# A change to a kernel

A Trainium2 kernel in Tile for eight cores. Each change is traced through the code before it is run; then its result is given, and at the end why.

## The inputs

From the reference program:

~~~python
kernel_name = 'mk_seq_postln_d1_jaxref_r4_e660eb'
~~~

The reference program's inputs, by name, type and shape, before any split over the cores:

~~~text
L0_attn_x: bfloat16 [4, 1024, 256]
L0_attn_norm_scale: bfloat16 [256]
L0_attn_w_in: bfloat16 [256, 1024]
L0_attn_conv_w: bfloat16 [4, 1, 512]
L0_attn_conv_b: bfloat16 [512]
L0_attn_A_log: bfloat16 [512, 16]
L0_attn_D: bfloat16 [512]
L0_attn_w_xproj: bfloat16 [512, 48]
L0_attn_w_dt: bfloat16 [16, 512]
L0_attn_b_dt: bfloat16 [512]
L0_attn_w_out: bfloat16 [512, 256]
L0_ffn_norm_weight: bfloat16 [256]
L0_ffn_router_w: bfloat16 [8, 256]
L0_ffn_sw1: bfloat16 [256, 1024]
L0_ffn_sb1: bfloat16 [1024]
L0_ffn_sw2: bfloat16 [1024, 256]
L0_ffn_sb2: bfloat16 [256]
L0_ffn_ew1: bfloat16 [8, 256, 1024]
L0_ffn_eb1: bfloat16 [8, 1024]
L0_ffn_ew2: bfloat16 [8, 1024, 256]
L0_ffn_eb2: bfloat16 [8, 256]
~~~

## The kernel

This version passes the check below.

~~~python
import contextlib
import concourse.tile as tile
import concourse.bass as bass
from concourse import mybir
from concourse.kernels.custom_comms.mesh import (
    tile_mesh_allgather_device,
    tile_mesh_alltoall_device,
)
BF = mybir.dt.bfloat16
F32 = mybir.dt.float32
FR = mybir.dt.float32r
A = mybir.AluOpType
F = mybir.ActivationFunctionType
AX = mybir.AxisListType
GROUPS = [list(range(8))]
T = 256
NCH = 4
NB = T // 128
EARLY = [8, 0, 1, 2, 3, 4]
LATE = [5, 6, 7]
EORDER = [8, 0, 1, 2, 3, 4, 5, 6, 7]
def input_shard_spec():
    return {
        "L0_attn_A_log": ("core_a", None),
        "L0_attn_D": ("core_a",),
        "L0_attn_b_dt": ("core_a",),
        "L0_attn_w_dt": (None, "core_a"),
    }
def kernel(tc, ins, outs):
    nc = tc.nc
    V, S, G, PE = nc.vector, nc.scalar, nc.gpsimd, nc.tensor
    P = lambda n: ins["L0_attn_" + n].ap()
    Q = lambda n: ins["L0_ffn_" + n].ap()
    out = outs[0]
    pid = nc.sync.partition_id()
    b = nc.sync.snap(pid % 4)
    h = nc.sync.snap(pid // 4)
    hoff = nc.sync.snap(h * 256)
    ooff = nc.sync.snap(256 - h * 256)
    with contextlib.ExitStack() as st:
        pool = lambda name, bufs, **k: st.enter_context(tc.tile_pool(name=name, bufs=bufs, **k))
        cst = pool("cst", 1)
        dram = pool("dram", 2, space=bass.MemoryType.DRAM)
        ps = pool("ps", 1, space=bass.MemoryType.PSUM)
        sb = pool("sb", 2)
        frcm = tc.tile_pool(name="frp", bufs=1)
        frp = frcm.__enter__()
        st.enter_context(tc.manual_schedule(engines={mybir.EngineType.Activation, mybir.EngineType.SP}))
        W = lambda shape: ps.tile(shape, F32, name="w", tag="w", bufs=5)
        dma = nc.sync.dma_start
        col = lambda ap: ap.rearrange("(k p) -> p k", p=128)
        x_sb = frp.tile([128, 8, 256], BF, name="x_sb")
        xv = P("x")[bass.ds(b, 1), :, :].rearrange("o (n p) d -> p (o n) d", p=128)
        dma(out=x_sb[:, 0:2, :], in_=xv[:, 0:2, :])
        w_in = P("w_in").rearrange("(k p) c -> p k c", p=128)
        win_sb = frp.tile([128, 2, 768], BF, name="win_sb")
        dma(out=win_sb[:, :, 0:256], in_=w_in[:, :, bass.ds(hoff, 256)])
        cw = P("conv_w").rearrange("k o c -> o k c")
        cwb = frp.tile([128, 4, 512], BF, name="cwb")
        dma(out=cwb[:, :, 0:256], in_=cw[:, :, bass.ds(hoff, 256)].broadcast_to([128, 4, 256]))
        dma(out=win_sb[:, :, 256:512], in_=w_in[:, :, bass.ds(ooff, 256)])
        dma(out=cwb[:, :, 256:512], in_=cw[:, :, bass.ds(ooff, 256)].broadcast_to([128, 4, 256]))
        ns_bf = frp.tile([128, 2], BF, name="ns_bf")
        dma(out=ns_bf[:], in_=col(P("norm_scale")))
        cb_bf = frp.tile([128, 4], BF, name="cb_bf")
        dma(out=cb_bf[:, 0:2], in_=col(P("conv_b")[bass.ds(hoff, 256)]))
        dma(out=cb_bf[:, 2:4], in_=col(P("conv_b")[bass.ds(ooff, 256)]))
        wx_bf = frp.tile([128, 4, 48], BF, name="wx_bf")
        wxp = P("w_xproj")
        dma(out=wx_bf[:, 0:2, :], in_=wxp[bass.ds(hoff, 256), :].rearrange("(k p) n -> p k n", p=128))
        dma(out=wx_bf[:, 2:4, :], in_=wxp[bass.ds(ooff, 256), :].rearrange("(k p) n -> p k n", p=128))
        wdt_bf = frp.tile([16, 256], BF, name="wdt_bf")
        dma(out=wdt_bf[:], in_=P("w_dt"))
        bdt_bf = frp.tile([128, 2], BF, name="bdt_bf")
        dma(out=bdt_bf[:], in_=col(P("b_dt")))
        alog_bf = frp.tile([128, 2, 16], BF, name="alog_bf")
        dma(out=alog_bf[:], in_=P("A_log").rearrange("(k p) n -> p k n", p=128))
        d_bf = frp.tile([128, 2], BF, name="d_bf")
        dma(out=d_bf[:], in_=col(P("D")))
        dma(out=win_sb[:, :, 512:768], in_=w_in[:, :, bass.ds(nc.sync.snap(hoff + 512), 256)])
        dma(out=x_sb[:, 2:8, :], in_=xv[:, 2:8, :])
        identf = cst.tile([128, 128], F32, name="identf")
        G.memset(identf[:], 1.0)
        G.affine_select(out=identf[:], in_=identf[:], compare_op=A.is_equal, fill=0.0, base=0, pattern=[[-1, 128]], channel_multiplier=1)
        ident = cst.tile([128, 128], FR, name="ident")
        V.tensor_copy(ident[:], identf[:])
        neghalf = cst.tile([128, 8], F32, name="neghalf")
        G.memset(neghalf[:], -0.5)
        iota8 = cst.tile([128, 8], F32, name="iota8")
        G.iota(iota8[:], pattern=[[1, 8]], base=0, channel_multiplier=0, allow_small_or_imprecise_dtypes=True)
        zero = cst.tile([128, 8], F32, name="zero")
        G.memset(zero[:], 0.0)
        def f32of(src, shape, name, eng=G, dt=F32):
            t = cst.tile(shape, dt, name=name)
            eng.tensor_copy(t[:], src[:])
            return t
        hnT = frp.tile([128, 2, 3 + 1024], FR, name="hnT")
        for k in range(2):
            G.tensor_copy(hnT[:, k, 0:3], zero[:, 0:3])
        ss = cst.tile([128, 8], F32, name="ss")
        rr = cst.tile([128, 8], F32, name="rr")
        ns = cst.tile([128, 2], F32, name="ns")
        V.tensor_copy(ns[:], ns_bf[:])
        def rms_stat(j0, j1):
            n = j1 - j0
            sq = frp.tile([128, n, 256], F32, name="sqf", bufs=1)
            V.tensor_tensor(sq[:], x_sb[:, j0:j1, :], x_sb[:, j0:j1, :], A.mult)
            V.reduce_sum(ss[:, j0:j1], sq[:], axis=AX.X)
            G.tensor_scalar(ss[:, j0:j1], ss[:, j0:j1], 1.0 / 256, 1e-5, A.mult, A.add)
            G.tensor_tensor(rr[:, j0:j1], ss[:, j0:j1], neghalf[:, 0:n], A.pow)
        def rms_apply(i, act):
            hn = frp.tile([128, 256], FR, name="hn", bufs=2)
            V.tensor_scalar(hn[:], x_sb[:, i, :], rr[:, i : i + 1], None, A.mult)
            pt = W([128, 2, 128])
            for k in range(2):
                PE.matmul(pt[:, k, :], hn[:, 128 * k : 128 * k + 128], ident[:], start=True, stop=True)
            for k in range(2):
                o = hnT[:, k, 3 + 128 * i : 3 + 128 * i + 128]
                if act:
                    S.activation(o, pt[:, k, :], F.Copy, scale=ns[:, k : k + 1])
                else:
                    V.tensor_scalar(o, pt[:, k, :], ns[:, k : k + 1], None, A.mult)
        rms_stat(0, 2)
        wk = frp.tile([128, 2, 4, 512], FR, name="wk")
        for hh in range(2):
            for k in range(2):
                sl = slice(256 * hh, 256 * hh + 256)
                for tp in range(2):
                    eng = V if k == 0 else G
                    tsl = slice(2 * tp, 2 * tp + 2)
                    eng.tensor_tensor(wk[:, k, tsl, sl], win_sb[:, k, None, sl].broadcast_to([128, 2, 256]), cwb[:, tsl, sl], A.mult)
        rms_apply(0, True)
        rms_apply(1, True)
        cb = f32of(cb_bf, [128, 4], "cb", V)
        wx = f32of(wx_bf, [128, 4, 48], "wx", V, dt=FR)
        wdt = f32of(wdt_bf, [16, 256], "wdt", V, dt=FR)
        bdt = f32of(bdt_bf, [128, 2], "bdt", V)
        an = cst.tile([128, 2, 16], F32, name="an")
        S.activation(an[:], alog_bf[:], F.Exp)
        V.tensor_scalar(an[:], an[:], -1.0, None, A.mult)
        df = f32of(d_bf, [128, 2], "df")
        diagD = cst.tile([128, 2, 128], FR, name="diagD")
        for k in range(2):
            G.tensor_scalar(diagD[:, k, :], identf[:], df[:, k : k + 1], 1.0, A.mult, A.mult)
        wres = frp.tile([128, 2, 256], FR, name="wres")
        G.tensor_copy(wres[:], win_sb[:, :, 512:768])
        carry = [[cst.tile([128, 16], F32, name=f"carry{p}{g}") for g in range(2)] for p in range(2)]
        L = {"w": {}}
        def load_expert(e, pl):
            t1 = pl.tile([128, 2, 1024], BF, name=f"w1_{e}", bufs=1)
            s1 = Q("sw1") if e == 8 else Q("ew1")[e]
            dma(out=t1[:], in_=s1.rearrange("(k p) n -> p k n", p=128))
            t2 = pl.tile([128, 8, 256], BF, name=f"w2_{e}", bufs=1)
            s2 = Q("sw2") if e == 8 else Q("ew2")[e]
            dma(out=t2[:], in_=s2.rearrange("(k p) n -> p k n", p=128))
            L["w"][e] = (t1, t2)
        ch = {j: {} for j in range(NCH)}
        def conv(j):
            c = ch[j]
            t0 = j * T
            xs = sb.tile([128, 2, T], FR, name="xs", bufs=3)
            xo = frp.tile([128, 2, T], FR, name="xo", bufs=3)
            for g in range(4):
                pc = W([128, T])
                i = 0
                for k in range(2):
                    for tap in range(4):
                        PE.matmul(pc[:], wk[:, k, tap, 128 * g : 128 * g + 128], hnT[:, k, t0 + tap : t0 + tap + T], start=i == 0, stop=i == 7)
                        i += 1
                S.activation((xs if g < 2 else xo)[:, g % 2, :], pc[:], F.Silu, bias=cb[:, g : g + 1])
            c["xs"], c["xo"] = xs, xo
        def convres(j):
            c = ch[j]
            t0 = j * T
            res = sb.tile([128, 2, T], F32, name="res", bufs=4)
            pc = W([128, 2, T])
            for g in range(2):
                for k in range(2):
                    PE.matmul(pc[:, g, :], wres[:, k, 128 * g : 128 * g + 128], hnT[:, k, t0 + 3 : t0 + 3 + T], start=k == 0, stop=k == 1)
            S.activation(res[:], pc[:], F.Silu)
            c["res"] = res
        def proj(j):
            c = ch[j]
            xg = lambda g: (c["xs"] if g < 2 else c["xo"])[:, g % 2, :]
            pp = W([48, T])
            for g in range(4):
                PE.matmul(pp[:], wx[:, g, :], xg(g), start=g == 0, stop=g == 3)
            pr = sb.tile([48, T], FR, name="pr", bufs=3)
            V.tensor_copy(pr[:], pp[:])
            pb = W([128, NB, 16])
            for tb in range(NB):
                for g in range(4):
                    PE.matmul(pb[:, tb, :], xg(g)[:, 128 * tb : 128 * tb + 128], wx[:, g, 16:32], start=g == 0, stop=g == 3)
            bT = sb.tile([128, NB, 16], F32, name="bT", bufs=4)
            V.tensor_copy(bT[:], pb[:])
            cd = dram.tile([16, T], F32, name="cd", bufs=4)
            dma(out=cd[:], in_=pr[32:48, :].bitcast(F32))
            c["pr"], c["bT"], c["cd"] = pr, bT, cd
        def delta(j):
            c = ch[j]
            pd = W([128, 2, T])
            for g in range(2):
                PE.matmul(pd[:, g, :], wdt[:, 128 * g : 128 * g + 128], c["pr"][0:16, :], start=True, stop=True)
            dl = sb.tile([128, 2, T], F32, name="dl", bufs=4)
            for g in range(2):
                S.activation(dl[:, g, :], pd[:, g, :], F.Softplus, bias=bdt[:, g : g + 1])
            c["dl"] = dl
        def ufront(j):
            c = ch[j]
            u = sb.tile([128, 2, T], FR, name="u", bufs=1)
            V.tensor_tensor(u[:], c["dl"][:], c["xs"][:].bitcast(F32), A.mult)
            uT = sb.tile([128, NB, 2, 128], FR, name="uT", bufs=2)
            pu = W([128, NB, 2, 128])
            for tb in range(NB):
                for g in range(2):
                    PE.matmul(pu[:, tb, g, :], u[:, g, 128 * tb : 128 * tb + 128], ident[:], start=True, stop=True)
            S.activation(uT[:], pu[:], F.Copy)
            c["uT"] = uT
        def mkdiag(j, n0):
            c = ch[j]
            r = []
            for tb in range(NB):
                dg = sb.tile([128, 4, 128], FR, name="dg", bufs=6)
                eng = V if j == 0 else G
                eng.tensor_tensor(dg[:], identf[:, None, :].broadcast_to([128, 4, 128]), c["bT"][:, tb, n0 : n0 + 4, None].broadcast_to([128, 4, 128]), A.mult)
                r.append(dg)
            c["dg", n0] = r
        def bcast(j, n0):
            t = sb.tile([128, 4, T], F32, name="cbc", bufs=3)
            dma(out=t[:], in_=ch[j]["cd"][n0 : n0 + 4, :][None].broadcast_to([128, 4, T]))
            ch[j]["cb", n0] = t
        NQ = 8 * NCH
        qd = lambda s: (s // 8, 4 * ((s % 8) // 2), s % 2)
        def q_exp(s):
            j, n0, g = qd(s)
            c = ch[j]
            for n in range(n0, n0 + 4):
                a = sb.tile([128, T], F32, name="a", bufs=10)
                S.activation(a[:], c["dl"][:, g, :], F.Exp, scale=an[:, g, n : n + 1])
                c["a", g, n] = a
        def q_ub(s):
            j, n0, g = qd(s)
            c = ch[j]
            if g == 0 and n0 == 0:
                c["y"] = ps.tile([128, 2, T], F32, name="y", tag="y", bufs=1)
                c["os"] = sb.tile([128, 8, 2, T // 8], FR, name="osend", bufs=1)
            ubs = []
            for m in range(2):
                ub = ps.tile([128, 2, T], F32, name="ub", tag="ub", bufs=2)
                for tb in range(NB):
                    PE.matmul(ub[:, :, 128 * tb : 128 * tb + 128], c["uT"][:, tb, g, :], c["dg", n0][tb][:, 2 * m : 2 * m + 2, :], start=True, stop=True)
                ubs.append(ub)
            c["ub"] = ubs
        def q_scan(s):
            j, n0, g = qd(s)
            c = ch[j]
            ht = sb.tile([128, 4, T], F32, name="ht", bufs=2)
            for n in range(4):
                init = 0.0 if j == 0 else carry[(j - 1) % 2][g][:, n0 + n : n0 + n + 1]
                V.tensor_tensor_scan(ht[:, n, :], c["a", g, n0 + n][:], c["ub"][n // 2][:, n % 2, :], init, A.mult, A.add)
            if j < NCH - 1:
                V.tensor_copy(carry[j % 2][g][:, n0 : n0 + 4], ht[:, :, T - 1])
            hc = sb.tile([128, 4, T], FR, name="hc", bufs=2)
            G.tensor_tensor(hc[:], ht[:], c["cb", n0][:], A.mult)
            c["hc", n0, g] = hc
        def q_sum(s):
            j, n0, g = qd(s)
            c = ch[j]
            if n0 == 0:
                PE.matmul(c["y"][:, g, :], diagD[:, g, :], c["xs"][:, g, :], start=g == 0, stop=False, skip_group_check=True)
            hc = c["hc", n0, g]
            for n in range(4):
                PE.matmul(c["y"][:, g, :], ident[:], hc[:, n, :], start=False, stop=n0 + n == 15, skip_group_check=True)
            if n0 == 12:
                V.tensor_tensor(
                    c["os"][:, :, g, :],
                    c["y"][:, g, :].rearrange("p (s i) -> p s i", s=8),
                    c["res"][:, g, :].rearrange("p (s i) -> p s i", s=8),
                    A.mult,
                )
                if g == 1:
                    recv = sb.tile([128, 2, 8, T // 8], FR, name="recv", bufs=1)
                    tile_mesh_alltoall_device(tc, recv[:], c["os"][:], "R p S g i -> S p g R i", replica_groups=GROUPS)
                    push_ffn(j, recv, s)
        def layernorm(src, dst, eps):
            lt = L["late"]
            stt = lt.tile([128, 6], F32, name="bst")
            V.bn_stats(stt[:], src[:])
            mv = lt.tile([128, 2], F32, name="bmv")
            V.bn_aggr(mv[:], stt[:])
            ve = lt.tile([128, 1], F32, name="bve")
            G.tensor_scalar(ve[:], mv[:, 1:2], 1.0, eps, A.mult, A.add)
            rs = lt.tile([128, 1], F32, name="brs")
            G.tensor_tensor(rs[:], ve[:], neghalf[:, 0:1], A.pow)
            V.tensor_scalar(dst[:], src[:], mv[:, 0:1], rs[:], A.subtract, A.mult)
        def ffn_a(s, j, recv):
            lt = L["late"]
            po = W([128, 256])
            rv = recv[:].rearrange("p g (h b) i -> p h g (b i)", h=2)
            for hh in range(2):
                for g in range(2):
                    PE.matmul(po[:], rv[:, hh, g, :], wout[:, 2 * hh + g, :], start=hh + g == 0, stop=hh + g == 2)
            y1 = lt.tile([128, 256], F32, name="y1")
            V.scalar_tensor_tensor(y1[:], x_own[:, j, :], 2.0, po[:], A.mult, A.add)
            x1 = lt.tile([128, 256], F32, name="x1")
            layernorm(y1, x1, 1e-5)
            sq = lt.tile([128, 256], F32, name="sq", bufs=1)
            V.tensor_tensor(sq[:], x1[:], x1[:], A.mult)
            sv = lt.tile([128, 1], F32, name="sv")
            V.reduce_sum(sv[:], sq[:], axis=AX.X)
            sv2 = lt.tile([128, 1], F32, name="sv2")
            G.tensor_scalar(sv2[:], sv[:], 1.0 / 256, 1e-8, A.mult, A.add)
            rs = lt.tile([128, 1], F32, name="rs2")
            G.tensor_tensor(rs[:], sv2[:], neghalf[:, 0:1], A.pow)
            nm = lt.tile([128, 256], FR, name="nm", bufs=1)
            V.tensor_scalar(nm[:], x1[:], rs[:], None, A.mult)
            s["nm"], s["x1"] = nm, x1
        def ffn_b(s):
            lt = L["late"]
            pt = W([128, 2, 128])
            for k in range(2):
                PE.matmul(pt[:, k, :], s["nm"][:, 128 * k : 128 * k + 128], ident[:], start=True, stop=True)
            nmr = lt.tile([128, 2, 128], FR, name="nmr", bufs=1)
            nmb = lt.tile([128, 2, 128], BF, name="nmb")
            for k in range(2):
                S.activation(nmr[:, k, :], pt[:, k, :], F.Copy, scale=nw[:, k : k + 1])
            G.tensor_copy(nmb[:], nmr[:].bitcast(F32))
            pl = W([128, 8])
            for k in range(2):
                PE.matmul(pl[:], nmr[:, k, :], rw[:, k, :], start=k == 0, stop=k == 1)
            lg = lt.tile([128, 8], F32, name="lg")
            V.tensor_scalar(lg[:], pl[:], -1.0, 85.0, A.mult, A.min)
            s["nmb"], s["lg"] = nmb, lg
        def ffn_c(s):
            lt = L["late"]
            ex = lt.tile([128, 8], F32, name="ex")
            S.activation(ex[:], s["lg"][:], F.Exp)
            pr1 = lt.tile([128, 8], F32, name="pr1")
            V.tensor_scalar(pr1[:], ex[:], 1.0, None, A.add)
            prb = lt.tile([128, 8], F32, name="prb")
            V.reciprocal(prb[:], pr1[:])
            m8 = lt.tile([128, 8], F32, name="m8")
            i8 = lt.tile([128, 8], mybir.dt.uint32, name="i8")
            V.max(m8[:], prb[:])
            V.max_index(i8[:], m8[:], prb[:])
            i8f = lt.tile([128, 2], F32, name="i8f")
            V.tensor_copy(i8f[:], i8[:, 0:2])
            dn = lt.tile([128, 1], F32, name="dn")
            V.tensor_scalar(dn[:], m8[:, 0:1], m8[:, 1:2], 1e-6, A.add, A.add)
            rd = lt.tile([128, 1], F32, name="rd")
            V.reciprocal(rd[:], dn[:])
            mk = lt.tile([128, 8], F32, name="mk")
            V.tensor_scalar(mk[:], iota8[:], i8f[:, 0:1], None, A.is_equal)
            mk2 = lt.tile([128, 8], F32, name="mk2")
            V.scalar_tensor_tensor(mk2[:], iota8[:], i8f[:, 1:2], mk[:], A.is_equal, A.add)
            wg = lt.tile([128, 9], F32, name="wg")
            V.scalar_tensor_tensor(wg[:, 0:8], prb[:], rd[:], mk2[:], A.mult, A.mult)
            V.memset(wg[:, 8:9], 1.0)
            wgr = lt.tile([128, 10], FR, name="wgr")
            V.tensor_copy(wgr[:, 0:9], wg[:])
            pw = W([9, 128])
            PE.matmul(pw[:], wgr[:, 0:9], ident[:], start=True, stop=True)
            wT = lt.tile([9, 128], BF, name="wT")
            V.tensor_copy(wT[:], pw[:])
            pb2 = W([128, 256])
            PE.matmul(pb2[:], wT[:], b2_bf[:], start=True, stop=True)
            acc = lt.tile([128, 256], F32, name="acc", bufs=2)
            V.tensor_tensor(acc[:], s["x1"][:], pb2[:], A.add)
            s["wg"], s["acc"] = wg, acc
        def ffn_e1(s, e):
            nmb = s["nmb"]
            w1 = L["w"][e][0]
            hT = L["late"].tile([128, 8, 128], BF, name="hT", bufs=2)
            be = 0 if e == 8 else 1 + e
            for m0 in range(0, 8, 4):
                ph = W([128, 4, 128])
                for m in range(m0, m0 + 4):
                    for k in range(2):
                        PE.matmul(ph[:, m - m0, :], w1[:, k, 128 * m : 128 * m + 128], nmb[:, k, :], start=k == 0, stop=k == 1)
                for m in range(m0, m0 + 4):
                    if m == 7:
                        V.tensor_scalar(hT[:, m, :], ph[:, m - m0, :], b1[:, be, m : m + 1], 0.0, A.add, A.max)
                    else:
                        S.activation(hT[:, m, :], ph[:, m - m0, :], F.Relu, bias=b1[:, be, m : m + 1])
            s["hT", e] = hT
        def ffn_e2(s, e):
            hT = s["hT", e]
            w2 = L["w"][e][1]
            po = W([128, 256])
            for m in range(8):
                PE.matmul(po[:], hT[:, m, :], w2[:, m, :], start=m == 0, stop=m == 7)
            acc2 = L["late"].tile([128, 256], F32, name="acc", bufs=2)
            V.scalar_tensor_tensor(acc2[:], po[:], s["wg"][:, e : e + 1], s["acc"][:], A.mult, A.add)
            s["acc"] = acc2
        def ffn_end(s, j):
            lt = L["late"]
            ob = lt.tile([128, 256], BF, name="ob")
            layernorm(s["acc"], ob, 1e-5)
            every = lt.tile([128, 8, 256], BF, name="every", bufs=1)
            tile_mesh_allgather_device(tc, every[:], ob[:], "R P F -> S P R F", replica_groups=GROUPS)
            i = T // 8
            for bb in range(4):
                dma(out=out[bb, T * j : T * j + T, :].rearrange("(r i) d -> i r d", r=8), in_=every[i * bb : i * bb + i, :, :])
        fifo = []
        def drain(now, maxn):
            n = 0
            while fifo and fifo[0][0] <= now and n < maxn:
                n += fifo.pop(0)[1]() or 0
        def push_ffn(j, recv, now):
            s = {}
            f = lambda t, fn, cost: fifo.append((t, lambda: (fn(), cost)[1]))
            f(now + 2, lambda: ffn_a(s, j, recv), 0)
            f(now + 3, lambda: ffn_b(s), 0)
            f(now + 4, lambda: ffn_c(s), 0)
            for i, e in enumerate(EORDER):
                def step(e=e, i=i):
                    ffn_e1(s, e)
                    if i:
                        ffn_e2(s, EORDER[i - 1])
                f(now + 4, step, 1)
            f(now + 4, lambda: ffn_e2(s, EORDER[-1]), 0)
            f(now + 4, lambda: ffn_end(s, j), 0)
        def late_loads():
            nonlocal x_own, wout, nw, rw, b1, b2_bf
            wout_bf = frp.tile([128, 4, 256], BF, name="wout_bf")
            dma(out=wout_bf[:], in_=P("w_out").rearrange("(k p) d -> p k d", p=128))
            x_own = cst.tile([128, NCH, 256], BF, name="x_own")
            for bb in range(4):
                dma(
                    out=x_own[32 * bb : 32 * bb + 32, :, :],
                    in_=P("x")[bb].rearrange("(j r i) d -> r i j d", j=NCH, r=8)[bass.ds(pid, 1)].rearrange("o i j d -> (o i) j d"),
                )
            nw_bf = frp.tile([128, 2], BF, name="nw_bf")
            dma(out=nw_bf[:], in_=col(Q("norm_weight")))
            rw_bf = frp.tile([128, 2, 8], BF, name="rw_bf")
            for k in range(2):
                dma(out=rw_bf[:, k, :], in_=Q("router_w")[:, 128 * k : 128 * k + 128].rearrange("e p -> p e"))
            b1_bf = frp.tile([128, 9, 8], BF, name="b1_bf")
            dma(out=b1_bf[:, 0, :], in_=Q("sb1").rearrange("(m p) -> p m", p=128))
            for e in range(8):
                dma(out=b1_bf[:, 1 + e, :], in_=Q("eb1")[e].rearrange("(m p) -> p m", p=128))
            b2_bf = cst.tile([9, 256], BF, name="b2_bf")
            dma(out=b2_bf[0:8, :], in_=Q("eb2"))
            dma(out=b2_bf[8:9, :], in_=Q("sb2")[None, :])
            wout = f32of(wout_bf, [128, 4, 256], "wout", dt=FR)
            nw = f32of(nw_bf, [128, 2], "nw")
            rw = f32of(rw_bf, [128, 2, 8], "rw", dt=FR)
            b1 = f32of(b1_bf, [128, 9, 8], "b1")
        x_own = wout = nw = rw = b1 = b2_bf = None
        conv(0)
        proj(0)
        convres(0)
        delta(0)
        ufront(0)
        mkdiag(0, 0)
        for n0 in (0, 4):
            bcast(0, n0)
        mkdiag(0, 4)
        q_ub(0)
        q_exp(0)
        q_exp(1)
        rms_stat(2, 8)
        for i in range(2, 8):
            rms_apply(i, False)
        late_loads()
        def phase_b():
            for j in range(1, NCH):
                conv(j)
                convres(j)
            for j in range(1, NCH):
                proj(j)
                delta(j)
            ufront(1)
            frcm.__exit__(None, None, None)
            L["late"] = st.enter_context(tc.tile_pool(name="late", bufs=2, reuse_waits="tile"))
        for s in range(NQ):
            j, n0, g = qd(s)
            if s + 2 < NQ:
                j2, n2, g2 = qd(s + 2)
                if g2 == 0 and n2 >= 4 or (g2 == 0 and n2 == 0):
                    if (j2, n2) not in ((0, 0), (0, 4)):
                        bcast(j2, n2)
                        mkdiag(j2, n2)
                q_exp(s + 2)
            q_scan(s)
            if s + 1 < NQ:
                q_ub(s + 1)
            if s >= 1:
                q_sum(s - 1)
            if s == 1:
                phase_b()
            if s >= 8 and s % 8 == 3 and j + 1 < NCH:
                ufront(j + 1)
            if 1 <= s <= 6:
                load_expert(EARLY[s - 1], cst)
            if 7 <= s <= 9:
                load_expert(LATE[s - 7], L["late"])
            drain(s, 2 if len(fifo) > 8 else 1)
        q_sum(NQ - 1)
        drain(10000, 10000)
~~~

## The check

Each version is built for the chip and then run in the instruction-level simulator with its race detector on. The run must end, and the outputs must be finite and agree with the reference within bounds. A version can fail by a data race, a semaphore race, a deadlock, NaN or inf, wrong values, a read of memory that it has not written, or a refusal by the build. The simulator fills memory that was never written with NaN and refuses most reads of bytes that still belong to an earlier tile. Tile gives a tile its slot at its first write; tiles of one tag take their slots in the order in which the code first writes them, while other ready work may be reordered; a deadlock over slots is found when the kernel is built.

## Change 1, to the kernel above

~~~diff
--- before.py
+++ after.py
@@ -16,8 +16,8 @@
 T = 256
 NCH = 4
 NB = T // 128
-EARLY = [8, 0, 1, 2, 3, 4]
-LATE = [5, 6, 7]
+EARLY = [8, 0, 1, 2, 3]
+LATE = [4, 5, 6, 7]
 EORDER = [8, 0, 1, 2, 3, 4, 5, 6, 7]
 def input_shard_spec():
     return {
@@ -52,6 +52,8 @@
         x_sb = frp.tile([128, 8, 256], BF, name="x_sb")
         xv = P("x")[bass.ds(b, 1), :, :].rearrange("o (n p) d -> p (o n) d", p=128)
         dma(out=x_sb[:, 0:2, :], in_=xv[:, 0:2, :])
+        ns_bf = frp.tile([128, 2], BF, name="ns_bf")
+        dma(out=ns_bf[:], in_=col(P("norm_scale")))
         w_in = P("w_in").rearrange("(k p) c -> p k c", p=128)
         win_sb = frp.tile([128, 2, 768], BF, name="win_sb")
         dma(out=win_sb[:, :, 0:256], in_=w_in[:, :, bass.ds(hoff, 256)])
@@ -60,8 +62,6 @@
         dma(out=cwb[:, :, 0:256], in_=cw[:, :, bass.ds(hoff, 256)].broadcast_to([128, 4, 256]))
         dma(out=win_sb[:, :, 256:512], in_=w_in[:, :, bass.ds(ooff, 256)])
         dma(out=cwb[:, :, 256:512], in_=cw[:, :, bass.ds(ooff, 256)].broadcast_to([128, 4, 256]))
-        ns_bf = frp.tile([128, 2], BF, name="ns_bf")
-        dma(out=ns_bf[:], in_=col(P("norm_scale")))
         cb_bf = frp.tile([128, 4], BF, name="cb_bf")
         dma(out=cb_bf[:, 0:2], in_=col(P("conv_b")[bass.ds(hoff, 256)]))
         dma(out=cb_bf[:, 2:4], in_=col(P("conv_b")[bass.ds(ooff, 256)]))
@@ -77,8 +77,8 @@
         dma(out=alog_bf[:], in_=P("A_log").rearrange("(k p) n -> p k n", p=128))
         d_bf = frp.tile([128, 2], BF, name="d_bf")
         dma(out=d_bf[:], in_=col(P("D")))
+        dma(out=x_sb[:, 2:8, :], in_=xv[:, 2:8, :])
         dma(out=win_sb[:, :, 512:768], in_=w_in[:, :, bass.ds(nc.sync.snap(hoff + 512), 256)])
-        dma(out=x_sb[:, 2:8, :], in_=xv[:, 2:8, :])
         identf = cst.tile([128, 128], F32, name="identf")
         G.memset(identf[:], 1.0)
         G.affine_select(out=identf[:], in_=identf[:], compare_op=A.is_equal, fill=0.0, base=0, pattern=[[-1, 128]], channel_multiplier=1)
@@ -103,34 +103,43 @@
         V.tensor_copy(ns[:], ns_bf[:])
         def rms_stat(j0, j1):
             n = j1 - j0
-            sq = frp.tile([128, n, 256], F32, name="sqf", bufs=1)
-            V.tensor_tensor(sq[:], x_sb[:, j0:j1, :], x_sb[:, j0:j1, :], A.mult)
-            V.reduce_sum(ss[:, j0:j1], sq[:], axis=AX.X)
+            for i in range(j0, j1):
+                junk = frp.tile([128, 256], BF, name="junk", bufs=2)
+                S.activation(junk[:], x_sb[:, i, :], F.Square, accum_out=ss[:, i : i + 1])
             G.tensor_scalar(ss[:, j0:j1], ss[:, j0:j1], 1.0 / 256, 1e-5, A.mult, A.add)
             G.tensor_tensor(rr[:, j0:j1], ss[:, j0:j1], neghalf[:, 0:n], A.pow)
-        def rms_apply(i, act):
-            hn = frp.tile([128, 256], FR, name="hn", bufs=2)
-            V.tensor_scalar(hn[:], x_sb[:, i, :], rr[:, i : i + 1], None, A.mult)
-            pt = W([128, 2, 128])
-            for k in range(2):
-                PE.matmul(pt[:, k, :], hn[:, 128 * k : 128 * k + 128], ident[:], start=True, stop=True)
-            for k in range(2):
-                o = hnT[:, k, 3 + 128 * i : 3 + 128 * i + 128]
-                if act:
-                    S.activation(o, pt[:, k, :], F.Copy, scale=ns[:, k : k + 1])
-                else:
-                    V.tensor_scalar(o, pt[:, k, :], ns[:, k : k + 1], None, A.mult)
+        def rms_apply(i0, heng, eeng):
+            pt = W([128, 2, 256])
+            for i in range(2):
+                hn = frp.tile([128, 256], FR, name="hn", bufs=2)
+                heng.tensor_scalar(hn[:], x_sb[:, i0 + i, :], rr[:, i0 + i : i0 + i + 1], 1.0, A.mult, A.mult)
+                for k in range(2):
+                    PE.matmul(pt[:, k, 128 * i : 128 * i + 128], hn[:, 128 * k : 128 * k + 128], ident[:], start=True, stop=True)
+            o = hnT[:, :, 3 + 128 * i0 : 3 + 128 * i0 + 256]
+            if eeng is S:
+                S.activation(o, pt[:], F.Copy)
+            else:
+                eeng.tensor_copy(o, pt[:])
         rms_stat(0, 2)
         wk = frp.tile([128, 2, 4, 512], FR, name="wk")
-        for hh in range(2):
-            for k in range(2):
-                sl = slice(256 * hh, 256 * hh + 256)
-                for tp in range(2):
-                    eng = V if k == 0 else G
-                    tsl = slice(2 * tp, 2 * tp + 2)
-                    eng.tensor_tensor(wk[:, k, tsl, sl], win_sb[:, k, None, sl].broadcast_to([128, 2, 256]), cwb[:, tsl, sl], A.mult)
-        rms_apply(0, True)
-        rms_apply(1, True)
+        def build_wk(hh, k, tp, eng):
+            sl = slice(256 * hh, 256 * hh + 256)
+            tsl = slice(2 * tp, 2 * tp + 2)
+            eng.tensor_tensor(wk[:, k, tsl, sl], wns[:, k, None, sl].broadcast_to([128, 2, 256]), cwb[:, tsl, sl], A.mult)
+        wns = frp.tile([128, 2, 512], F32, name="wns")
+        for k in range(2):
+            V.tensor_scalar(wns[:, k, 0:256], win_sb[:, k, 0:256], ns[:, k : k + 1], None, A.mult)
+        build_wk(0, 0, 0, V)
+        rms_apply(0, V, S)
+        build_wk(0, 1, 0, G)
+        build_wk(0, 0, 1, V)
+        build_wk(0, 1, 1, V)
+        for k in range(2):
+            V.tensor_scalar(wns[:, k, 256:512], win_sb[:, k, 256:512], ns[:, k : k + 1], None, A.mult)
+        build_wk(1, 0, 0, V)
+        build_wk(1, 1, 0, G)
+        build_wk(1, 0, 1, V)
+        build_wk(1, 1, 1, G)
         cb = f32of(cb_bf, [128, 4], "cb", V)
         wx = f32of(wx_bf, [128, 4, 48], "wx", V, dt=FR)
         wdt = f32of(wdt_bf, [16, 256], "wdt", V, dt=FR)
@@ -143,7 +152,8 @@
         for k in range(2):
             G.tensor_scalar(diagD[:, k, :], identf[:], df[:, k : k + 1], 1.0, A.mult, A.mult)
         wres = frp.tile([128, 2, 256], FR, name="wres")
-        G.tensor_copy(wres[:], win_sb[:, :, 512:768])
+        for k in range(2):
+            G.tensor_scalar(wres[:, k, :], win_sb[:, k, 512:768], ns[:, k : k + 1], 1.0, A.mult, A.mult)
         carry = [[cst.tile([128, 16], F32, name=f"carry{p}{g}") for g in range(2)] for p in range(2)]
         L = {"w": {}}
         def load_expert(e, pl):
@@ -158,8 +168,8 @@
         def conv(j):
             c = ch[j]
             t0 = j * T
-            xs = sb.tile([128, 2, T], FR, name="xs", bufs=3)
-            xo = frp.tile([128, 2, T], FR, name="xo", bufs=3)
+            xs = sb.tile([128, 2, T], FR, name="xs", bufs=2)
+            xo = frp.tile([128, 2, T], FR, name="xo", bufs=1)
             for g in range(4):
                 pc = W([128, T])
                 i = 0
@@ -172,7 +182,7 @@
         def convres(j):
             c = ch[j]
             t0 = j * T
-            res = sb.tile([128, 2, T], F32, name="res", bufs=4)
+            res = sb.tile([128, 2, T], F32, name="res", bufs=2)
             pc = W([128, 2, T])
             for g in range(2):
                 for k in range(2):
@@ -185,13 +195,13 @@
             pp = W([48, T])
             for g in range(4):
                 PE.matmul(pp[:], wx[:, g, :], xg(g), start=g == 0, stop=g == 3)
-            pr = sb.tile([48, T], FR, name="pr", bufs=3)
+            pr = sb.tile([48, T], FR, name="pr", bufs=2)
             V.tensor_copy(pr[:], pp[:])
             pb = W([128, NB, 16])
             for tb in range(NB):
                 for g in range(4):
                     PE.matmul(pb[:, tb, :], xg(g)[:, 128 * tb : 128 * tb + 128], wx[:, g, 16:32], start=g == 0, stop=g == 3)
-            bT = sb.tile([128, NB, 16], F32, name="bT", bufs=4)
+            bT = sb.tile([128, NB, 16], F32, name="bT", bufs=2)
             V.tensor_copy(bT[:], pb[:])
             cd = dram.tile([16, T], F32, name="cd", bufs=4)
             dma(out=cd[:], in_=pr[32:48, :].bitcast(F32))
@@ -201,7 +211,7 @@
             pd = W([128, 2, T])
             for g in range(2):
                 PE.matmul(pd[:, g, :], wdt[:, 128 * g : 128 * g + 128], c["pr"][0:16, :], start=True, stop=True)
-            dl = sb.tile([128, 2, T], F32, name="dl", bufs=4)
+            dl = sb.tile([128, 2, T], F32, name="dl", bufs=2)
             for g in range(2):
                 S.activation(dl[:, g, :], pd[:, g, :], F.Softplus, bias=bdt[:, g : g + 1])
             c["dl"] = dl
@@ -214,14 +224,17 @@
             for tb in range(NB):
                 for g in range(2):
                     PE.matmul(pu[:, tb, g, :], u[:, g, 128 * tb : 128 * tb + 128], ident[:], start=True, stop=True)
-            S.activation(uT[:], pu[:], F.Copy)
+            if j:
+                S.activation(uT[:], pu[:], F.Copy)
+            else:
+                V.tensor_copy(uT[:], pu[:])
             c["uT"] = uT
         def mkdiag(j, n0):
             c = ch[j]
             r = []
             for tb in range(NB):
                 dg = sb.tile([128, 4, 128], FR, name="dg", bufs=6)
-                eng = V if j == 0 else G
+                eng = V if j == 0 and n0 == 0 else G
                 eng.tensor_tensor(dg[:], identf[:, None, :].broadcast_to([128, 4, 128]), c["bT"][:, tb, n0 : n0 + 4, None].broadcast_to([128, 4, 128]), A.mult)
                 r.append(dg)
             c["dg", n0] = r
@@ -235,7 +248,7 @@
             j, n0, g = qd(s)
             c = ch[j]
             for n in range(n0, n0 + 4):
-                a = sb.tile([128, T], F32, name="a", bufs=10)
+                a = sb.tile([128, T], F32, name="a", bufs=16)
                 S.activation(a[:], c["dl"][:, g, :], F.Exp, scale=an[:, g, n : n + 1])
                 c["a", g, n] = a
         def q_ub(s):
@@ -283,7 +296,7 @@
                     tile_mesh_alltoall_device(tc, recv[:], c["os"][:], "R p S g i -> S p g R i", replica_groups=GROUPS)
                     push_ffn(j, recv, s)
         def layernorm(src, dst, eps):
-            lt = L["late"]
+            lt = sb
             stt = lt.tile([128, 6], F32, name="bst")
             V.bn_stats(stt[:], src[:])
             mv = lt.tile([128, 2], F32, name="bmv")
@@ -294,7 +307,7 @@
             G.tensor_tensor(rs[:], ve[:], neghalf[:, 0:1], A.pow)
             V.tensor_scalar(dst[:], src[:], mv[:, 0:1], rs[:], A.subtract, A.mult)
         def ffn_a(s, j, recv):
-            lt = L["late"]
+            lt = sb
             po = W([128, 256])
             rv = recv[:].rearrange("p g (h b) i -> p h g (b i)", h=2)
             for hh in range(2):
@@ -316,7 +329,7 @@
             V.tensor_scalar(nm[:], x1[:], rs[:], None, A.mult)
             s["nm"], s["x1"] = nm, x1
         def ffn_b(s):
-            lt = L["late"]
+            lt = sb
             pt = W([128, 2, 128])
             for k in range(2):
                 PE.matmul(pt[:, k, :], s["nm"][:, 128 * k : 128 * k + 128], ident[:], start=True, stop=True)
@@ -332,7 +345,7 @@
             V.tensor_scalar(lg[:], pl[:], -1.0, 85.0, A.mult, A.min)
             s["nmb"], s["lg"] = nmb, lg
         def ffn_c(s):
-            lt = L["late"]
+            lt = sb
             ex = lt.tile([128, 8], F32, name="ex")
             S.activation(ex[:], s["lg"][:], F.Exp)
             pr1 = lt.tile([128, 8], F32, name="pr1")
@@ -370,18 +383,22 @@
         def ffn_e1(s, e):
             nmb = s["nmb"]
             w1 = L["w"][e][0]
-            hT = L["late"].tile([128, 8, 128], BF, name="hT", bufs=2)
-            be = 0 if e == 8 else 1 + e
+            s["ph", e] = []
             for m0 in range(0, 8, 4):
                 ph = W([128, 4, 128])
                 for m in range(m0, m0 + 4):
                     for k in range(2):
                         PE.matmul(ph[:, m - m0, :], w1[:, k, 128 * m : 128 * m + 128], nmb[:, k, :], start=k == 0, stop=k == 1)
-                for m in range(m0, m0 + 4):
-                    if m == 7:
-                        V.tensor_scalar(hT[:, m, :], ph[:, m - m0, :], b1[:, be, m : m + 1], 0.0, A.add, A.max)
-                    else:
-                        S.activation(hT[:, m, :], ph[:, m - m0, :], F.Relu, bias=b1[:, be, m : m + 1])
+                s["ph", e].append(ph)
+        def ffn_relu(s, e, nd):
+            hT = sb.tile([128, 8, 128], BF, name="hT", bufs=2)
+            be = 0 if e == 8 else 1 + e
+            for m in range(8):
+                p = s["ph", e][m // 4][:, m % 4, :]
+                if m % 4 >= 4 - (nd + 1 - m // 4) // 2:
+                    V.tensor_scalar(hT[:, m, :], p, b1[:, be, m : m + 1], 0.0, A.add, A.max)
+                else:
+                    S.activation(hT[:, m, :], p, F.Relu, bias=b1[:, be, m : m + 1])
             s["hT", e] = hT
         def ffn_e2(s, e):
             hT = s["hT", e]
@@ -389,37 +406,38 @@
             po = W([128, 256])
             for m in range(8):
                 PE.matmul(po[:], hT[:, m, :], w2[:, m, :], start=m == 0, stop=m == 7)
-            acc2 = L["late"].tile([128, 256], F32, name="acc", bufs=2)
+            acc2 = sb.tile([128, 256], F32, name="acc", bufs=2)
             V.scalar_tensor_tensor(acc2[:], po[:], s["wg"][:, e : e + 1], s["acc"][:], A.mult, A.add)
             s["acc"] = acc2
         def ffn_end(s, j):
-            lt = L["late"]
+            lt = sb
             ob = lt.tile([128, 256], BF, name="ob")
             layernorm(s["acc"], ob, 1e-5)
             every = lt.tile([128, 8, 256], BF, name="every", bufs=1)
             tile_mesh_allgather_device(tc, every[:], ob[:], "R P F -> S P R F", replica_groups=GROUPS)
+            s["every"] = every
+        def ffn_out(s, j):
             i = T // 8
             for bb in range(4):
-                dma(out=out[bb, T * j : T * j + T, :].rearrange("(r i) d -> i r d", r=8), in_=every[i * bb : i * bb + i, :, :])
+                dma(out=out[bb, T * j : T * j + T, :].rearrange("(r i) d -> i r d", r=8), in_=s["every"][i * bb : i * bb + i, :, :])
+        chain = []
         fifo = []
-        def drain(now, maxn):
-            n = 0
-            while fifo and fifo[0][0] <= now and n < maxn:
-                n += fifo.pop(0)[1]() or 0
+        def run_chain(now):
+            while chain and chain[0][0] <= now:
+                chain.pop(0)[1]()
         def push_ffn(j, recv, now):
             s = {}
-            f = lambda t, fn, cost: fifo.append((t, lambda: (fn(), cost)[1]))
-            f(now + 2, lambda: ffn_a(s, j, recv), 0)
-            f(now + 3, lambda: ffn_b(s), 0)
-            f(now + 4, lambda: ffn_c(s), 0)
+            f = lambda t, fn: chain.append((now + t, fn))
+            f(2, lambda: ffn_a(s, j, recv))
+            f(4, lambda: ffn_b(s))
+            f(5, lambda: ffn_c(s))
             for i, e in enumerate(EORDER):
-                def step(e=e, i=i):
-                    ffn_e1(s, e)
-                    if i:
-                        ffn_e2(s, EORDER[i - 1])
-                f(now + 4, step, 1)
-            f(now + 4, lambda: ffn_e2(s, EORDER[-1]), 0)
-            f(now + 4, lambda: ffn_end(s, j), 0)
+                fifo.append((now + 6, s, e, EORDER[i - 1] if i else None, j))
+        def fin(s, j, now):
+            ffn_e2(s, EORDER[-1])
+            ffn_end(s, j)
+            chain.append((now + 3, lambda: ffn_out(s, j)))
+            chain.sort(key=lambda c: c[0])
         def late_loads():
             nonlocal x_own, wout, nw, rw, b1, b2_bf
             wout_bf = frp.tile([128, 4, 256], BF, name="wout_bf")
@@ -449,52 +467,76 @@
         x_own = wout = nw = rw = b1 = b2_bf = None
         conv(0)
         proj(0)
-        convres(0)
         delta(0)
+        rms_stat(2, 8)
+        q_exp(0)
         ufront(0)
         mkdiag(0, 0)
-        for n0 in (0, 4):
-            bcast(0, n0)
+        bcast(0, 0)
         mkdiag(0, 4)
         q_ub(0)
-        q_exp(0)
         q_exp(1)
-        rms_stat(2, 8)
-        for i in range(2, 8):
-            rms_apply(i, False)
+        q_exp(2)
+        bcast(0, 4)
+        for i in (2, 4, 6):
+            rms_apply(i, G, V)
         late_loads()
-        def phase_b():
-            for j in range(1, NCH):
-                conv(j)
-                convres(j)
-            for j in range(1, NCH):
-                proj(j)
-                delta(j)
-            ufront(1)
-            frcm.__exit__(None, None, None)
-            L["late"] = st.enter_context(tc.tile_pool(name="late", bufs=2, reuse_waits="tile"))
+        def phase_b(j):
+            conv(j)
+            if j == 1:
+                convres(0)
+            convres(j)
+            proj(j)
+            delta(j)
+        PB = {3: 1, 8: 2, 13: 3}
         for s in range(NQ):
             j, n0, g = qd(s)
+            run_chain(s)
+            steps = []
+            if fifo and fifo[0][0] <= s:
+                steps.append(fifo.pop(0))
+                ffn_e1(steps[0][1], steps[0][2])
             if s + 2 < NQ:
                 j2, n2, g2 = qd(s + 2)
-                if g2 == 0 and n2 >= 4 or (g2 == 0 and n2 == 0):
-                    if (j2, n2) not in ((0, 0), (0, 4)):
-                        bcast(j2, n2)
-                        mkdiag(j2, n2)
-                q_exp(s + 2)
+                if g2 == 0 and (j2, n2) not in ((0, 0), (0, 4)):
+                    bcast(j2, n2)
+                    mkdiag(j2, n2)
+            if s + 3 < NQ:
+                q_exp(s + 3)
+            for _, fs, e, pe, fj in steps:
+                ffn_relu(fs, e, 2)
             q_scan(s)
             if s + 1 < NQ:
                 q_ub(s + 1)
             if s >= 1:
                 q_sum(s - 1)
-            if s == 1:
-                phase_b()
-            if s >= 8 and s % 8 == 3 and j + 1 < NCH:
+            for _, fs, e, pe, fj in steps:
+                if pe is not None:
+                    ffn_e2(fs, pe)
+                if e == EORDER[-1]:
+                    fin(fs, fj, s)
+            if s in PB:
+                phase_b(PB[s])
+                if PB[s] == 3:
+                    frcm.__exit__(None, None, None)
+                    L["late"] = st.enter_context(tc.tile_pool(name="late", bufs=1, reuse_waits="tile"))
+                    for e in LATE:
+                        load_expert(e, L["late"])
+            if s == 0:
+                for e in EARLY:
+                    load_expert(e, cst)
+            if s % 8 == 5 and j + 1 < NCH:
                 ufront(j + 1)
-            if 1 <= s <= 6:
-                load_expert(EARLY[s - 1], cst)
-            if 7 <= s <= 9:
-                load_expert(LATE[s - 7], L["late"])
-            drain(s, 2 if len(fifo) > 8 else 1)
         q_sum(NQ - 1)
-        drain(10000, 10000)
+        now = NQ
+        while fifo or chain:
+            run_chain(now)
+            if fifo and fifo[0][0] <= now:
+                _, fs, e, pe, fj = fifo.pop(0)
+                ffn_e1(fs, e)
+                ffn_relu(fs, e, 4)
+                if pe is not None:
+                    ffn_e2(fs, pe)
+                if e == EORDER[-1]:
+                    fin(fs, fj, now)
+            now += 1
~~~

### Trace

**Step 1. The diff in order.**
- `EARLY` loses expert 4 and `LATE` gains it. `ns_bf` and x DMAs move.
- `rms_stat` becomes ScalarE Square with `accum_out` into `ss`, plus a bf16 `junk`.
- `rms_apply` handles two blocks per `W([128, 2, 256])` and no longer applies `ns`. `wns` and `wres` now carry it.
- Rings: `xs` 3→2, `xo` 3→1, `res` 4→2, `pr` 3→2, `bT` 4→2, `dl` 4→2, `a` 10→16.
- The `uT` copy and `mkdiag` choose engines by j and n0.
- FFN tiles move from `late` to `sb`. `ffn_e1` is split from `ffn_relu`, and `ffn_out` from `ffn_end`.
- One `fifo` becomes `chain` plus `fifo`. `phase_b` is split over s = 3, 8, 13, `ufront` moves to s%8==5, and `late` opens at s = 13.

**Step 2. Arithmetic of the norm.** Is `ns` lost or applied twice? `hnT` now holds x·rr. `wk` is built from `wns = win_sb * ns`, and `wres` takes `ns[:, k : k + 1]`. Channel k·128+p matches the partition in both, so it is applied once on each path. `wns[:, k, 0:256]` is written before the hh=0 builds and 256:512 before hh=1.

**Step 3. Operand legality.** `rms_apply(i, G, V)` uses G only for `hn` from `x_sb`, both in SBUF, and V reads `pt` from PSUM. `pt` is 2·256·4 = 2048 B, one bank. Each matmul there is its own group on its own columns, so a later start clears bits and loses no data, as the Trainium skill's PSUM page states. `accum_out` is fp32 `ss`; only `junk` is bf16. Nothing is refused here.

**Step 4. Space, in bytes per partition.**
- `cst`: constants 11552 + five experts 40960 = 52512.
- `sb`: recurrent tiles 82176 (`a` 16384, `dg` and `cbc` 12288 each, `ht` and `hc` 8192 each, the rest 24832) + FFN tiles 21376 = 103552.
- `frp`: `x_sb` 4096, `win_sb` 3072, `cwb` 4096, small loads 1088, `hnT` 8224, `junk` 1024, `hn` 2048, `wk` 16384, `wns` 4096, `wres` 2048, `xo` 2048, late staging 2272 = 50496.
- Sum 206560 against about 212,800 usable. It fits with about 6,200 to spare. `late` needs 32768, less than `frp`.

**Step 5. Shrunk rings.** Tile j first writes at: j=1 s=3, j=2 s=8, j=3 s=13.
- `xs`: `xs3` replaces `xs1`, whose last readers are `q_sum(8)` and `q_sum(9)` at s=9 and 10. `xo` is read only by its own `proj`.
- `dl`: `dl3` replaces `dl1`. `q_exp(15)` is issued at s=12. Clear.
- `bT`: `mkdiag(1,12)` is issued at s=12, before `bT3`.
- `res`: `res2` at s=8 replaces `res0`, read by `q_sum(6)` and `q_sum(7)`, both written above `phase_b(2)`. `res3` at s=13 replaces `res1`, whose readers `q_sum(14)` and `q_sum(15)` come at s=15 and 16.

**Step 6. Does `res3` deadlock?** The ScalarE order is fixed, so its queue stops at `res3` until `q_sum(15)` has run. That needs `a` for s=14 and 15 (`q_exp` at s=11 and 12, ahead in the queue), `uT1` (s=5), `dg` and `cbc` of (1,12) (s=12), and `os` freed by the exchange at s=8. Scans and sums use `ub` and `y`, not `w`. No later ScalarE or SP instruction is needed. It is a stall, not a cycle.

**Step 7. Other rings.** `a`: `q_exp(s+3)` before `q_scan(s)` keeps 4·4 = 16 live, equal to the bufs. `uT2` at s=13 replaces `uT0`, last read by `q_ub(7)` at s=6. `w`: the two `ph` tiles are consumed by `ffn_relu` before `po`. Late expert 4 is loaded at s=13 and used at index 5, s=18.

**Step 8. The split queue: can two FFNs overlap in shared rings?** `q_sum(7)` runs in iteration 8 and passes its own s, so now=7. For j=0, `ffn_a` is at 9, `ffn_b` at 11, `ffn_c` at 12, and the fifo starts at 13. One entry is popped per iteration, so index i runs at s=13+i and the last, with `fin`, at s=21. For j=1, now=15: `ffn_a` 17, `ffn_b` 19, `ffn_c` 20, fifo from 21. So `ffn_c` of j=1 falls before `fin` of j=0. The old code placed both FFNs in a single fifo, which kept them apart.

**Step 9. Rings touched by the overlap.** `nmb` (2): j=0 lives to s=21 and j=1 comes at 19, two live. `wg` (2): j=1 at s=20, two live. `nm` and `nmr` are consumed inside their chain. `acc` remains.

**Step 10. The `acc` ring by hand.** `ffn_c` writes `acc = lt.tile(..., name="acc", bufs=2)` with `lt = sb`; `ffn_e2` writes `acc2 = sb.tile([128, 256], F32, name="acc", bufs=2)`. Are these one tag, given different Python variables? `f32of` uses one variable `t` for many simultaneously live tiles in the one-buffer `cst`, so the tag must follow `name`. They share two slots.

For j=0, A0 comes at s=12, A1 at s=14 (i=1), and A6 at s=19. At s=20 `run_chain(20)` goes first: `ffn_c` of j=1 writes B0 in A5's slot, free once A6 exists. Live now are A6 and B0. In the same iteration `ffn_e2(fs, pe)` for i=7 must write A7:
`V.scalar_tensor_tensor(acc2[:], po[:], s["wg"][:, e : e + 1], s["acc"][:], ...)`, where `s["acc"]` is A6.

A6 cannot be released, because its reader is the very instruction that needs a slot. B0 is released only by j=1's first `ffn_e2` at s=23, which writes B1. B1's first write comes after A7, A8 and A9 in the tag's order. A7 waits for B0's reader, and B0's reader waits for A7. Free ordering on VectorE does not help, since first writes within a tag keep code order. The cycle depends on no timing.

**Step 11. Weighing.** Space, the norm algebra and the shrunk rings close; `res3` is only a stall. The `acc` ring needs three simultaneous tiles with two slots on every schedule, and a slot deadlock is found when the kernel is built, before any value is computed. The forecast is a deadlock at the A7 write of s=20. The internals of the two mesh exchanges are not printed and do not bear on this.

Verdict before the run: it deadlocks (chance of passing: 4 in 100).

### Result

The version deadlocked.

~~~text
concourse.bass_interp.DeadlockException: Deadlock detected!
Tile wg_2332 (needed by I-2334, InstMemset from kernel.py::371) is waiting for a slot of tag 'wg' (without tag= or offset=, a tile's tag is its name) of pool 'sb' (bufs=2); all of that tag's slots are held by wg_1007, wg_1684.
Tile acc_1765 (needed by I-1766, InstTensorScalarPtr from kernel.py::410) is waiting for a slot of tag 'acc' (without tag= or offset=, a tile's tag is its name) of pool 'sb' (bufs=2); all of that tag's slots are held by acc_1662, acc_1695.
Tile ht_2386 (needed by I-2387, InstTensorScalarPtr from kernel.py::273) is waiting for a slot of tag 'ht' (without tag= or offset=, a tile's tag is its name) of pool 'sb' (bufs=2); all of that tag's slots are held by ht_2207, ht_2284.
Tile ub_2393 (needed by I-2394, InstMatmult from kernel.py::264) is waiting for a slot of tag 'ub' (without tag= or offset=, a tile's tag is its name) of pool 'ps' (bufs=2); all of that tag's slots are held by ub_2291, ub_2294.
If the tiles on a line above must be live at the same time, raise bufs= for their tag or give some of them another tag.
Core 0, ins I-1830, InstTensorScalarPtr from kernel.py::410 deadlocked waiting for instruction I-1766, InstTensorScalarPtr from kernel.py::410 to complete in instruction I-1830
Core 0, ins I-1841, InstTensorScalarPtr from kernel.py::410 deadlocked waiting for instruction I-1830, InstTensorScalarPtr from kernel.py::410 to complete in instruction I-1841
Core 0, ins I-1844, InstBNStats from kernel.py::301 deadlocked waiting for instruction I-1841, InstTensorScalarPtr from kernel.py::410 to complete in instruction I-1844
Core 0, ins I-1846, InstBNStatsAggregate from kernel.py::303 deadlocked waiting for instruction I-1844, InstBNStats from kernel.py::301 to complete in instruction I-1846
Core 0, ins I-1848, InstTensorScalarPtr from kernel.py::305 deadlocked waiting for instruction I-1846, InstBNStatsAggregate from kernel.py::303 to complete in instruction I-1848
[cut]
~~~

## Trying a fix

Step 10 found this. By number order, `acc_1765` is its A7, and the holders `acc_1662` and `acc_1695` are A6 and B0, which follows `wg_1684`. The `wg`, `ht` and `ub` lines likely follow from it. Both `acc` declarations need a third slot.

~~~diff
--- before.py
+++ after.py
@@ -378,5 +378,5 @@
             pb2 = W([128, 256])
             PE.matmul(pb2[:], wT[:], b2_bf[:], start=True, stop=True)
-            acc = lt.tile([128, 256], F32, name="acc", bufs=2)
+            acc = lt.tile([128, 256], F32, name="acc", bufs=3)
             V.tensor_tensor(acc[:], s["x1"][:], pb2[:], A.add)
             s["wg"], s["acc"] = wg, acc
@@ -407,5 +407,5 @@
             for m in range(8):
                 PE.matmul(po[:], hT[:, m, :], w2[:, m, :], start=m == 0, stop=m == 7)
-            acc2 = sb.tile([128, 256], F32, name="acc", bufs=2)
+            acc2 = sb.tile([128, 256], F32, name="acc", bufs=3)
             V.scalar_tensor_tensor(acc2[:], po[:], s["wg"][:, e : e + 1], s["acc"][:], A.mult, A.add)
             s["acc"] = acc2
~~~

One waiting seed plus the accumulator being read and the one being written makes three. At most two FFNs overlap: seeds at s=20, 28 and 36, ends at 21, 30, 39 and 48. The slot adds 1024 bytes, leaving about 5,200 of the about 6,200. `wg` and `nmb` need only two. `every` is written at 21, 30, 39 and 48 and read three iterations later. The remaining risk is a hidden fault in the overlapping exchanges or the fixed ScalarE and SP orders. Chance of passing: 83 in 100.

The patched version passed the check.

The run confirms that a third `acc` slot breaks the cycle and that no second fault shows in this check; the patched version was not run on a chip. The patch cures the fault for the check, keeps the FFN overlap, adds no wait and gives up 1024 bytes per partition of `sb`. By the same count, holding each later chunk's `ffn_c` back until after `fin` of the chunk before it would also mend it, at the price of part of that overlap; this was not run. Holding back chunk 1's alone would not do, since chunk 2's seed at s=28 meets chunk 1's updates in the same way. The two edited lines were tested together.

## Why change 1 failed

The deciding rule is that tiles of one tag get their slots in the order in which the code first writes them, so a waiting chunk's seed keeps a slot while the running chunk's update needs two. The order of first writes is the check's rule, and the message states that a tag is the tile's name. Before the change the single `fifo` ran a chunk's `ffn_c` only after the previous chunk's `ffn_end`, so two slots were enough.

On a chip. The build stops while the instructions are being ordered, so no program exists and nothing reaches a chip.

The trace in hindsight. Step 10 decided it, with the overlap supplied by step 8; both hold. The byte sums of step 4 recount to 206560, with about 6,200 spare.

Step 10 took the tag to follow `name` by inference from `f32of`; the message now states it. The patched version keeps the smaller rings and the `res` stall of step 6, and its space total is 1024 bytes higher, so those doubts are closed for this check. The mesh exchange internals were left out and no finding rested on them.

To carry over. When a change lets two chunks' work overlap, recount each accumulator tag whose update allocates a new tile while reading the old: the running chunk needs two slots at an update, and a chunk waiting with its first sum needs one more.
